# A change to a kernel

A Trainium2 kernel in raw Bass. Each change is traced through the code before it is run; then its result is given, and at the end why.

## The inputs

From the reference program:

~~~python
kernel_name = 'mk_seq_postln_d1_jaxref_r8_41ce86'
_drawn_inputs = setup_inputs
def setup_inputs(seed: int=0):
    np.random.seed(seed)
    _w = jnp.asarray
    def _L0_attn_setup():
        import jax, jax.numpy as jnp
        import numpy as np
        HEADS = 16
        DIM_HEAD = 64
        B, T, C = (4, 256, 128)
        def apply_rope(x):
            d = x.shape[-1]
            seq_len = x.shape[1]
            inv_freq = 1.0 / 10000.0 ** (jnp.arange(0, d, 2, dtype=jnp.float32) / d)
            pos = jnp.arange(seq_len, dtype=jnp.float32)
            ang = pos[:, None] * inv_freq[None, :]
            sin = jnp.sin(ang)[None]
            cos = jnp.cos(ang)[None]
            x1, x2 = (x[..., 0::2], x[..., 1::2])
            rot = jnp.stack([x1 * cos - x2 * sin, x1 * sin + x2 * cos], axis=-1)
            return rot.reshape(x.shape)
        key = jax.random.key(seed)
        ks = jax.random.split(key, 6)
        inner = HEADS * DIM_HEAD
        w = 0.02
        return {'x': jax.random.normal(ks[0], (B, T, C), dtype=jnp.float32), 'Wq': jax.random.normal(ks[1], (C, inner), dtype=jnp.float32) * w, 'Wk': jax.random.normal(ks[2], (C, inner), dtype=jnp.float32) * w, 'Wv': jax.random.normal(ks[3], (C, inner), dtype=jnp.float32) * w, 'Wo': jax.random.normal(ks[4], (inner, C), dtype=jnp.float32) * w, 'bo': jnp.zeros((C,), dtype=jnp.float32)}
    _L0_attn_in = _L0_attn_setup()
    def _L0_ffn_setup():
        import jax, jax.numpy as jnp
        import numpy as np
        B, S, H, E, K, I = (4, 256, 128, 8, 2, 512)
        GATE_EPS = 1e-06
        LN_EPS = 1e-05
        key = jax.random.key(seed)
        k0, k1, k2, k3 = jax.random.split(key, 4)
        x = jax.random.normal(k0, (B, S, H), jnp.float32)
        gate_w = jax.random.normal(k1, (E, H), jnp.float32) * np.float32(np.sqrt(2.0 / (H + E)))
        expert_bias = jnp.zeros((E,), jnp.float32)
        w_up = jax.random.normal(k2, (E, I, H), jnp.float32) * np.float32(np.sqrt(2.0 / (H + I)))
        w_down = jax.random.normal(k3, (E, H, I), jnp.float32) * np.float32(np.sqrt(2.0 / (H + I)))
        return {'x': x, 'gate_w': gate_w, 'expert_bias': expert_bias, 'w_up': w_up, 'w_down': w_down}
    _L0_ffn_in = _L0_ffn_setup()
    _d = {'L0_attn_x': _L0_attn_in['x'], 'L0_attn_Wq': _L0_attn_in['Wq'], 'L0_attn_Wk': _L0_attn_in['Wk'], 'L0_attn_Wv': _L0_attn_in['Wv'], 'L0_attn_Wo': _L0_attn_in['Wo'], 'L0_attn_bo': _L0_attn_in['bo'], 'L0_ffn_gate_w': _L0_ffn_in['gate_w'], 'L0_ffn_expert_bias': _L0_ffn_in['expert_bias'], 'L0_ffn_w_up': _L0_ffn_in['w_up'], 'L0_ffn_w_down': _L0_ffn_in['w_down']}
    _x0 = _d['L0_attn_x']
    _d['L0_attn_x'] = jax.random.normal(jax.random.fold_in(jax.random.key(seed), 1), (8, 512, 128), dtype=_x0.dtype)
    del _x0
    return _d
def setup_inputs(seed=0):
    import zlib
    import numpy as np
    out = dict(_drawn_inputs(seed))
    spreads = {'L0_attn_bo': (0.0, 0.1), 'L0_ffn_expert_bias': (0.0, 0.1)}
    factors = {'L0_attn_Wq': 8.0, 'L0_attn_Wk': 8.0}
    for name, (base, spread) in spreads.items():
        noise = np.random.default_rng([zlib.crc32(name.encode()), seed]).standard_normal(out[name].shape)
        drawn = base * np.exp(spread * noise) if base else spread * noise
        out[name] = jnp.asarray(drawn.astype(out[name].dtype))
    for name, factor in factors.items():
        out[name] = (out[name] * factor).astype(out[name].dtype)
    return out
~~~

## The kernel

This version passes the check below. Parts that the changes do not touch are left out, as marked.

~~~python
import concourse.bass as bass
from concourse import mybir
from contextlib import ExitStack
F32 = mybir.dt.float32
F32R = mybir.dt.float32r
ALU = mybir.AluOpType
ACT = mybir.ActivationFunctionType
AX = mybir.AxisListType
P = 128
B, T, C = 8, 512, 128
D = 64
HEADS = 16
PAIRS = HEADS // 2
E, I = 8, 512
QB = T // P
NT = B * QB
IB = I // P
UNITS = B * PAIRS
BLK = 2 * QB
ORDER = [(0, 3), (1, 3), (0, 2), (1, 2), (0, 0), (1, 0), (0, 1), (1, 1)]
GROUPS = [[3], [2, 0], [1]]
FIRST_OF = [0, 2, 6]
DONE_BY = [2, 6, 8]
VS = 4
VBLOCKS = B * PAIRS // VS * QB
K = 2
# ... lines 27 to 31 left out
ROW = C + 2
XT = 4
LN_EPS = 1e-5
SEED, LOGITS_READ, SHIFTED, CHOSEN, RANKS_READ, SLOTS, ROUTE = 5, 6, 8, 19, 24, 32, 32
HIGH_AT, SPLIT_AT = 1, 3
STATS_AT, NORM_AT, TURN_AT, LOGITS_AT, PICK_AT, CHOOSE_AT, PLACE_AT = 1, 2, 3, 4, 5, 6, 7
# ... lines 38 to 45 left out
def build_block(nc, xT_h, x_h, wqk_h, wv_h, wo_h, bo_h, cos_h, sin_h, gate_h, ebias_h, wup_h, wdown_h, xrows, yrows, out_h):
    ctx = ExitStack()
    with ctx:
# ... lines 49 to 54 left out
        ident = sb("ident", [P, P])
        causal = sb("causal", [P, T])
        cos_t = sb("cos_t", [P, T])
        sin_t = sb("sin_t", [P, T])
        bo_t = sb("bo_t", [P, C])
        gate_t = sb("gate_t", [P, E])
        ebias_t = sb("ebias_t", [P, E])
        order = sb("order", [P, E])
        before_t = sb("before_t", [P, P])
        ones_t = sb("ones_t", [P, P])
# ... lines 65 to 71 left out
        x_acc = sb("x_acc", [P, NT, C])
# ... lines 73 to 77 left out
        wo = [sb(f"wo{i}", [P, C]) for i in range(2)]
# ... lines 79 to 81 left out
        PT = [sb(f"PT{i}", [P, 2, QB, T]) for i in range(2)]
# ... lines 83 to 87 left out
        q_cos, q_rot, k_cos, k_rot = (sb(n, [P, T]) for n in ("q_cos", "q_rot", "k_cos", "k_rot"))
# ... lines 89 to 95 left out
        x1T = sb("x1T", [P, T])
        x_first = x1T
        lg, wt, w2, cc, slots_f = (sb(n, [P, QB, E]) for n in ("lg", "wt", "w2", "cc", "slots_f"))
# ... lines 99 to 102 left out
        before_n = sb("before_n", [P, QB + 1, E])
        next_row = before_n[:, 0, :]
        slot_f = sb("slot_f", [P, K, QB])
        slot = [sb(f"slot{i}", [P, K, QB], I32) for i in range(2)]
        pay = [sb(f"pay{i}", [P, QB, K, ROW]) for i in range(2)]
# ... lines 108 to 117 left out
        wdown = sb("wdown", [P, E * IB, C])
# ... lines 119 to 123 left out
        ys = [sb(f"ys{i}", [P, C]) for i in range(XT)]
        y_row = [sb(f"y_row{i}", [P, 1], I32) for i in range(XT)]
        y_weight = [sb(f"y_weight{i}", [P, 1]) for i in range(XT)]
        f_acc = Pr_all[:, :, :].rearrange("p b (n c) -> p (b n) c", c=C)
# ... lines 128 to 132 left out
        SB = [ps(f"SB{i}") for i in range(4)]
        TB = ps("TB", (P, 2, 512))
        AB = ps("AB")
        OB = ps("OB")
        def v_bank(block):
            return [SB[3][:, :], TB[:, 0, :], TB[:, 1, :], OB[:, :]][block]
        XB, HB, FB = [AB, SB[3]], SB[0:2], [OB, SB[2]]
# ... lines 140 to 148 left out
        q_proj, k_proj, v_proj = sem("q_proj"), sem("k_proj"), sem("v_proj")
        q_read, k_read = sem("q_read"), sem("k_read")
        q_mul, k_mul = sem("q_mul"), sem("k_mul")
        q_ready, k_ready, v_ready = sem("q_ready"), sem("k_ready"), sem("v_ready")
# ... lines 153 to 160 left out
        o_ready = sem("o_ready")
# ... lines 162 to 165 left out
        routed = sem("routed")
        refined, x1_ready = sem("refined"), sem("x1_ready")
        pay_copied, x1_kept = sem("pay_copied"), sem("x1_kept")
        x1_tr, x1T_ready = sem("x1_tr"), sem("x1T_ready")
        logits_done = sem("logits_done")
        gate_exp = sem("gate_exp")
        ranked = sem("ranked")
# ... lines 173 to 194 left out
        def y_buf(b):
            flat = PT[b // 4][:, :, :, :].rearrange("p h b q -> p (h b q)")
            n = QB * K * C
            return flat[:, (b % 4) * n:(b % 4 + 1) * n].rearrange("p (t c) -> p t c", t=QB)
        block = ctx.enter_context(nc.Block())
        def wait(eng, semaphore, count):
            if not isinstance(count, int) or count > 0:
                eng.wait_ge(semaphore, count)
        def last_batch(batch):
            return batch == B - 1
        def attention_units(emit):
            for u in range(UNITS):
                emit(u, u % 2, u % PAIRS, u // PAIRS, u == 0, u == UNITS - 1)
# ... lines 208 to 223 left out
        def _(sp):
            def attention_loads(u, p, n, batch, first, last):
                if first:
                    sp.dma_start(x_first[:, :], xT_h[:, 0:T]).then_inc(x0_in, 16)
                    for i in range(PAIRS // 2):
                        sp.dma_start(w_stage[i][:, :], wqk_h[:, i * 4 * P:(i + 1) * 4 * P]).then_inc(wqk_in[i], 16)
                        if i == 0:
                            for dst, src in ((cos_t, cos_h), (sin_t, sin_h), (bo_t, bo_h), (gate_t, gate_h), (ebias_t, ebias_h)):
                                sp.dma_start(dst[:, :], src).then_inc(consts_in, 16)
                            sp.dma_start(wv[:, :], wv_h).then_inc(wv_in, 16)
                if n == 0 and not last_batch(batch):
                    wait(sp, x_high, batch)
                    wait(sp, x_split, batch)
# ... lines 237 to 239 left out
                wait(sp, y_done, u - 1)
# ... lines 241 to 243 left out
                if isinstance(u, int) and u == 1:
# ... lines 245 to 247 left out
                if n == TURN_AT and batch > 0:
                    copy_rows(batch - 1)
            def copy_rows(b):
                sp.wait_ge(x1_ready, (QB + 1) * (b + 1))
                sp.dma_start(pay[b % 2][:, :, 1, 0:C], pay[b % 2][:, :, 0, 0:C]).then_inc(pay_copied, 16)
                sp.dma_start(x_acc[:, b * QB:b * QB + QB, :], pay[b % 2][:, :, 0, 0:C]).then_inc(x1_kept, 16)
            attention_units(attention_loads)
            sp.wait_ge(pv_done, UNITS)
# ... lines 256 to 266 left out
            def tile_loads(t, s, first, last):
                wait(sp, x_tr, t - XT + 1)
                wait(sp, meta_taken, t - XT + 1)
# ... lines 270 to 284 left out
        def _(pool):
            nc.gpsimd.memset(ident[:, :], 0.0).then_inc(pool_set, 1)
# ... lines 287 to 290 left out
            nc.gpsimd.memset(before_t[:, :], 1.0).then_inc(pool_set, 1)
            nc.gpsimd.memset(ones_t[:, :], 1.0).then_inc(pool_set, 1)
# ... lines 293 to 299 left out
            nc.gpsimd.affine_select(out=before_t[:, :], in_=before_t[:, :], compare_op=ALU.is_gt, fill=0.0,
                                    base=0, pattern=[[1, P]], channel_multiplier=-1).then_inc(pool_set, 1)
            nc.gpsimd.affine_select(out=ident[:, :], in_=ident[:, :], compare_op=ALU.not_equal, fill=1.0,
# ... lines 303 to 306 left out
            def rotate_q(u, p):
                pool.wait_ge(q_read, u + 1)
                nc.gpsimd.tensor_tensor(q_rot[:, :], q_rot[:, :], sin_t[:, :], ALU.mult).then_inc(q_mul, 1)
                wait(pool, scored, BLK * (u - 1))
                pool.wait_ge(q_mul, u + 1)
                nc.gpsimd.tensor_tensor(qT[p][:, :], q_cos[:, :], q_rot[:, :], ALU.add).then_inc(q_ready, 1)
            def rotate_k(u, p):
                pool.wait_ge(k_read, u + 1)
                nc.gpsimd.tensor_tensor(k_rot[:, :], k_rot[:, :], sin_t[:, :], ALU.mult).then_inc(k_mul, 1)
                wait(pool, scored, BLK * (u - 1))
                pool.wait_ge(k_mul, u + 1)
                nc.gpsimd.tensor_tensor(kT[p][:, :], k_cos[:, :], k_rot[:, :], ALU.add).then_inc(k_ready, 1)
# ... lines 319 to 329 left out
            def norm_x1(b):
                pool.wait_ge(routed, ROUTE * b + SEED)
                wait(pool, rows_sent[b % 2], 16 * QB * K * (b // 2))
                for i in range(NEWTON):
                    done = NEWTON * 4 * b + 4 * i
                    wait(pool, refined, done)
                    nc.gpsimd.tensor_tensor(root_t[:, :], rstd[:, :], rstd[:, :], ALU.mult).then_inc(refined, 1)
                    pool.wait_ge(refined, done + 1)
                    nc.gpsimd.tensor_tensor(root_t[:, :], root_t[:, :], var_eps[:, :], ALU.mult).then_inc(refined, 1)
                    pool.wait_ge(refined, done + 2)
                    nc.gpsimd.tensor_scalar(root_t[:, :], root_t[:, :], -0.5, 1.5, ALU.mult, ALU.add).then_inc(refined, 1)
                    pool.wait_ge(refined, done + 3)
                    nc.gpsimd.tensor_tensor(rstd[:, :], rstd[:, :], root_t[:, :], ALU.mult).then_inc(refined, 1)
                pool.wait_ge(refined, NEWTON * 4 * (b + 1))
                for i in range(QB):
                    nc.gpsimd.tensor_scalar(pay[b % 2][:, i, 0, 0:C], x_acc[:, b * QB + i, :], mv[:, i, 0:1], rstd[:, i:i + 1],
                                            ALU.subtract, ALU.mult).then_inc(x1_ready, 1)
                nc.gpsimd.tensor_copy(pay[b % 2][:, :, :, C + 1], row_id[:, b * QB:b * QB + QB, :]).then_inc(x1_ready, 1)
            def rows_ready(b):
                pool.wait_ge(routed, ROUTE * b + SLOTS)
                pool.wait_ge(pay_copied, 16 * (b + 1))
            def send_row(b, choice):
                i, k = choice // K, choice % K
                nc.gpsimd.indirect_dma_start(
                    out=xrows, out_offset=bass.IndirectOffsetOnAxis(ap=slot[b % 2][:, k, i:i + 1], axis=0),
                    in_=pay[b % 2][:, i, k, :], in_offset=None).then_inc(rows_sent[b % 2], 16)
# ... lines 356 to 396 left out
            def sum_choices(b):
                y = y_buf(b)
                pool.wait_ge(y_in[b], 16)
                nc.gpsimd.tensor_tensor(f_acc[:, QB * b:QB * b + QB, :], y[:, :, 0:C], y[:, :, C:K * C],
                                        ALU.add).then_inc(y_summed, 1)
            def norm_last(b):
                i = QB * b + QB - 1
                pool.wait_ge(factors_ready, scaled(1, b))
                nc.gpsimd.tensor_scalar(f_acc[:, i, :], f_acc[:, i, :], mv2[:, 1, i, 0:1], rstd2[:, 1, i:i + 1],
                                        ALU.subtract, ALU.mult).then_inc(last_normed, 1)
            for k in range(3):
                sum_choices(k)
            for k in range(2, B + 2):
                if k + 1 < B:
                    sum_choices(k + 1)
                norm_last(k - 2)
        @block.tensor
        def _(pe):
            def project(bank, n, which, batch):
                at = (n % 2) * 2 * P + which * P
                if isinstance(batch, int) and batch == 0:
                    return nc.tensor.matmul(bank[:, :], w_stage[n // 2][:, at:at + P], x_first[:, :], start=True, stop=True)
                high, low = (wqk[:, n // 2, i, at:at + P] for i in range(2))
                nc.tensor.matmul(bank[:, :], high, x_hi[batch % 2][:, :], start=True, stop=False)
                nc.tensor.matmul(bank[:, :], low, x_hi[batch % 2][:, :], start=False, stop=False)
                return nc.tensor.matmul(bank[:, :], high, x_lo[batch % 2][:, :], start=False, stop=True)
            def project_q(u, n, batch):
                if isinstance(batch, int) and batch == 0:
                    pe.wait_ge(wqk_in[n // 2], 16)
                    pe.wait_ge(x0_in, 16)
# ... lines 427 to 442 stand in the diff
                tokens = slice(i * P, i * P + P)
                pairs = slice(group % 2 * VS * P, (group % 2 + 1) * VS * P)
                if bank is None:
                    bank = AB[:, :]
                    pe.wait_ge(k_read, block - QB + 2)
                if group < 3:
                    x = x_first
                    if block == 0:
                        pe.wait_ge(wv_in, 16)
                    if group == 2:
                        x = x_next
                        pe.wait_ge(x_next_in, 16)
                    last = nc.tensor.matmul(bank, x[:, tokens], wv[:, pairs], start=True, stop=True)
                else:
                    if i == 0:
                        pe.wait_ge(x_split, group // 2)
                        pe.wait_ge(wv_split, 2)
                    high, low = x_hi[group // 2 % 2][:, tokens], x_lo[group // 2 % 2][:, tokens]
                    nc.tensor.matmul(bank, high, wv_parts[:, 0, pairs], start=True, stop=False)
                    nc.tensor.matmul(bank, high, wv_parts[:, 1, pairs], start=False, stop=False)
                    last = nc.tensor.matmul(bank, low, wv_parts[:, 0, pairs], start=False, stop=True)
                last.then_inc(v_proj, 1)
            def score(u, p, group):
                for i, qb in enumerate(GROUPS[group]):
                    at = 3 * P * i
                    for h in range(2):
                        half = slice(D * h, D * h + D)
                        nc.tensor.matmul(SB[2 * (group % 2) + h][:, at:at + (qb + 1) * P], qT[p][half, qb * P:qb * P + P],
                                         kT[p][half, 0:(qb + 1) * P], start=True, stop=True).then_inc(scored, 1)
            def transpose(u, p, group):
                pe.wait_ge(exped, BLK * u + DONE_BY[group])
                if group == 2:
                    wait(pe, y_read, 2 * u - 1)
                else:
                    wait(pe, pt_ready, 3 * u + (group if group else -1))
                for i, qb in enumerate(GROUPS[group]):
                    for h in range(2):
                        j = ORDER.index((h, qb))
                        for kb in range(qb + 1):
                            if group == 2:
                                bank = SB[2][:, (2 * h + kb) * P:(2 * h + kb + 1) * P]
                            else:
                                bank = TB[:, h, (3 * i + kb) * P:(3 * i + kb + 1) * P]
                            last = nc.tensor.transpose(bank, Pr[j][:, kb * P:kb * P + P], ident[:, :])
                last.then_inc(transposed, 1)
# ... lines 488 to 493 stand in the diff
                    for h in range(2):
                        last = nc.tensor.matmul(OB[D * h:D * h + D, kb * P:T], V[:, u // VS % 2, kb, u % VS * P + D * h:u % VS * P + D * h + D],
                                                PT[p][:, h, kb, kb * P:T], start=(kb == QB - 1), stop=(kb == 0),
                                                skip_group_check=True)
                last.then_inc(pv_done, 1)
            def project_out(u, p):
                pe.wait_ge(wo_in[p], 16 * (u // 2 + 1))
                pe.wait_ge(o_ready, u + 1)
                for i in range(QB):
                    for h in range(2):
                        half = slice(D * h, D * h + D)
                        last = nc.tensor.matmul(SB[2 + h][:, i * P:i * P + P], OT[p][half, i * P:i * P + P],
                                                wo[p][half, :], start=True, stop=True)
# ... lines 507 to 529 stand in the diff
                    project_k(0, 0, 0, SB[2])
                    project_q(1, 1, 0)
                    for block in range(QB):
                        project_v(block, v_bank(block))
                    pe.wait_ge(pool_set, POOL_SET)
                following = ((n + 1) % PAIRS, batch + 1 if n == PAIRS - 1 else batch)
                second = ((n + 2) % PAIRS, batch + 1 if n >= PAIRS - 2 else batch)
                pe.wait_ge(q_ready, u + 1)
                pe.wait_ge(k_ready, u + 1)
                wait(pe, maxed, BLK * u)
# ... lines 540 to 555 stand in the diff
                    pe.wait_ge(v_ready, QB)
                else:
                    wait(pe, y_read, 2 * (u - 1))
                    pe.wait_ge(pt_ready, 3 * u)
                score(u, p, 1)
                pe.wait_ge(maxed, BLK * u + DONE_BY[0])
# ... lines 562 to 576 stand in the diff
            attention_units(attention)
            u = UNITS - 1
            for group in (1, 2):
                transpose(u, 1, group)
            attend(u, 1, PAIRS - 1)
            pe.wait_ge(pt_ready, 3 * u + 3)
            pe.wait_ge(y_read, 2 * u)
            project_out(u, 1)
            transpose_x1(B - 1, UNITS)
            logits(B - 1, UNITS)
            pe.wait_ge(routed, ROUTE * (B - 1) + LOGITS_READ)
            rank(B - 1, UNITS)
            def transpose_x(t, s):
                p = s % 2
                pe.wait_ge(xt_in[s], 16 * (t // XT + 1))
                nc.tensor.transpose(XB[p][:, 0:P], xt[s][:, 0:C], ident[:, :]).then_inc(x_tr, 1)
            def up(t, s):
                p = s % 2
                pe.wait_ge(w_ready, t + 1)
                pe.wait_ge(xT_ready, t + 1)
                for ib in range(IB):
                    last = nc.tensor.matmul(HB[p][:, ib * P:ib * P + P], w_tile[p][:, ib * P:ib * P + P], xT[p][:, :],
                                            start=True, stop=True)
                last.then_inc(up_done, 1)
            def down(t, s, e):
                p = s % 2
                pe.wait_ge(gelu_done, t + 1)
                wait(pe, y_ready, t - 1)
                for ib in range(IB):
                    last = nc.tensor.matmul(FB[p][:, 0:C], hT[p][:, ib * P:ib * P + P],
# ... lines 607 to 611 left out
            def ffn(t, s, first, last):
                if first:
                    pe.wait_ge(tables_ready, 1)
                    pe.wait_ge(w_in, 32)
                    pe.wait_ge(routed, ROUTE * B)
                    pe.wait_ge(y_read, 2 * UNITS)
                    pe.wait_ge(v_ready, VBLOCKS)
# ... lines 619 to 628 left out
        def _(act):
            def copy_v(block, bank=None):
                group, i = block // QB, block % QB
                act.wait_ge(v_proj, block + 1)
                if i == 0:
                    wait(act, pv_done, VS * (group - 1))
                nc.scalar.activation(V[:, group % 2, i, :], AB[:, :] if bank is None else bank, ACT.Copy).then_inc(v_ready, 1)
            def exp(u, p, j):
                g, (h, qb) = BLK * u + j, ORDER[j]
                group = [qb in members for members in GROUPS].index(True)
                act.wait_ge(maxed, g + 1)
                if j == FIRST_OF[group]:
                    wait(act, transposed, 3 * (u - 1) + group + 1)
                if j == 0:
                    wait(act, inverted, u - 1)
                n = (qb + 1) * P
                nc.scalar.activation(Pr[j][:, 0:n], Sm[j], ACT.Exp, bias=nmax[:, j:j + 1], scale=-1.0,
                                     accum_out=rsum[p][:, h * QB + qb:h * QB + qb + 1]).then_inc(exped, 1)
            def copy_pt(u, p, group):
                act.wait_ge(transposed, 3 * u + group + 1)
                if group == 0:
                    wait(act, pv_done, u - 1)
                for i, qb in enumerate(GROUPS[group]):
                    if group == 2:
                        source = SB[2][:, :].rearrange("k (h b q) -> k h b q", h=2, q=P)
                    else:
                        source = TB[:, :, 3 * P * i:(3 * i + qb + 1) * P].rearrange("k h (b q) -> k h b q", q=P)
                    last = nc.scalar.activation(PT[p][:, :, 0:qb + 1, qb * P:qb * P + P], source, ACT.Copy)
                last.then_inc(pt_ready, 1)
            def copy_o(u, p):
                act.wait_ge(pv_done, u + 1)
                wait(act, y_done, u - 1)
# ... lines 661 to 667 stand in the diff
            def attention(u, p, n, batch, first, last):
                if first:
                    for block in range(QB):
                        copy_v(block, v_bank(block))
                else:
                    copy_pt(u - 1, 1 - p, 1)
                    copy_pt(u - 1, 1 - p, 2)
                exp(u, p, 0)
                exp(u, p, 1)
                if not first:
                    copy_o(u - 1, 1 - p)
                if n == HIGH_AT and not last_batch(batch):
                    act.wait_ge(x_next_in, 16 * (batch + 1))
                    wait(act, k_proj, PAIRS * batch)
                    nc.scalar.activation(x_hi[(batch + 1) % 2][:, :], x_next[:, :], ACT.Copy).then_inc(x_high, 1)
                exp(u, p, 2)
                if u < VBLOCKS - QB:
                    copy_v(QB + u)
                exp(u, p, 3)
                copy_pt(u, p, 0)
                exp(u, p, 4)
                exp(u, p, 5)
                if batch > 0 and n == TURN_AT:
                    copy_x1T(batch - 1)
                exp(u, p, 6)
                exp(u, p, 7)
# ... lines 694 to 696 left out
            u = UNITS - 1
# ... lines 698 to 703 left out
            def copy_xT(t, s):
                act.wait_ge(x_tr, t + 1)
                nc.scalar.activation(xT[s % 2][:, :], XB[s % 2][:, 0:P], ACT.Copy).then_inc(xT_ready, 1)
# ... lines 707 to 715 left out
                of = slice(QB * b, QB * b + QB)
                act.wait_ge(var2, gathered(n, b))
                nc.scalar.activation(sd2[:, n, of], mv2[:, n, of, 1], ACT.Sqrt, bias=eps_t[:, 0:1]).then_inc(root2, 1)
            def norm2_of(n, b):
                act.wait_ge(factors_ready, scaled(n, b))
                for i in range(QB * b, QB * b + QB - n):
                    last = nc.scalar.activation(f_acc[:, i, :], f_acc[:, i, :], ACT.Identity,
                                                bias=shift2[:, n, i:i + 1], scale=rstd2[:, n, i:i + 1])
                last.then_inc(normed2, 1)
            for k in range(B + 2):
                if k < B:
                    root2_of(0, k)
                if k >= 2:
                    norm2_of(1, k - 2)
                if k < B:
                    norm2_of(0, k)
                if 1 <= k <= B:
                    root2_of(1, k - 1)
        @block.vector
        def _(dve):
            steps = [0]
            def done(ins):
                steps[0] += 1
                ins.then_inc(chain, 1)
                dve.wait_ge(chain, steps[0])
            swap = [i ^ 1 for i in range(32)]
# ... lines 742 to 749 stand in the diff
                nc.vector.tensor_tensor(k_cos[:, :], AB[:, :], cos_t[:, :], ALU.mult)
                nc.vector.stream_shuffle(k_rot[:, :], AB[:, :], swap).then_inc(k_read, 1)
            def first_k():
                dve.wait_ge(k_proj, 1)
                nc.vector.tensor_tensor(k_cos[:, :], SB[2][:, :], cos_t[:, :], ALU.mult)
                nc.vector.stream_shuffle(k_rot[:, :], SB[2][:, :], swap).then_inc(k_read, 1)
                dve.wait_ge(k_read, 1)
                nc.vector.tensor_tensor(k_rot[:, :], k_rot[:, :], sin_t[:, :], ALU.mult).then_inc(k_mul, 1)
                dve.wait_ge(k_mul, 1)
                nc.vector.tensor_tensor(kT[0][:, :], k_cos[:, :], k_rot[:, :], ALU.add).then_inc(k_ready, 1)
            def mask_max(u, j):
                h, qb = ORDER[j]
                group = [qb in members for members in GROUPS].index(True)
                n, at = (qb + 1) * P, 3 * P * GROUPS[group].index(qb)
                dve.wait_ge(scored, BLK * u + (DONE_BY[group] if len(GROUPS[group]) > 1 else j + 1))
                wait(dve, exped, BLK * (u - 1) + j + 1)
                nc.vector.tensor_tensor_reduce(out=Sm[j], in0=SB[2 * (group % 2) + h][:, at:at + n], in1=causal[:, T - n:T],
                                               scale=-0.125, scalar=HUGE, op0=ALU.add, op1=ALU.min,
                                               accum_out=nmax[:, j:j + 1]).then_inc(maxed, 1)
            def scale_y(u, p):
                dve.wait_ge(exped, BLK * (u + 1))
                wait(dve, y_read, 2 * u)
                nc.vector.reciprocal(rinv[:, :], rsum[p][:, :]).then_inc(inverted, 1)
                dve.wait_ge(inverted, u + 1)
                dve.wait_ge(y_done, u + 1)
                if u == 0:
                    dve.wait_ge(x_set, QB)
                for h in range(2):
                    if h == 1:
                        dve.wait_ge(y_read, 2 * u + 1)
                    for i in range(QB):
                        tile = x_tile(u // PAIRS, i)
                        last = nc.vector.scalar_tensor_tensor(
                            out=tile, in0=SB[2 + h][:, i * P:i * P + P], scalar=rinv[:, h * QB + i:h * QB + i + 1], in1=tile,
                            op0=ALU.mult, op1=ALU.add)
                    last.then_inc(y_read, 1)
            def over_e(t):
                return t[:, :].unsqueeze(2).to_broadcast([P, QB, E])
            def over_t(t):
                return t[:, :].unsqueeze(1).to_broadcast([P, QB, E])
            def normalize(b):
                dve.wait_ge(y_read, 2 * PAIRS * (b + 1))
                wait(dve, x1_ready, (QB + 1) * b)
                for i in range(QB):
                    last = nc.vector.bn_stats(st[:, i, :], x_tile(b, i))
                last.then_inc(routed, 1)
                dve.wait_ge(routed, ROUTE * b + 1)
                for i in range(QB):
                    last = nc.vector.bn_aggr(mv[:, i, :], st[:, i, :])
                last.then_inc(routed, 1)
                dve.wait_ge(routed, ROUTE * b + 2)
                nc.vector.tensor_scalar(var_eps[:, :], mv[:, :, 1], LN_EPS, None, ALU.add).then_inc(routed, 1)
                dve.wait_ge(routed, ROUTE * b + 3)
                nc.vector.tensor_scalar(half_bits[:, :], var_eps[:, :].bitcast(I32), 1, None,
                                        ALU.arith_shift_right).then_inc(routed, 1)
                dve.wait_ge(routed, ROUTE * b + 4)
                nc.vector.tensor_scalar(rstd[:, :].bitcast(I32), half_bits[:, :], -1.0, ROOT_SEED, ALU.mult,
                                        ALU.add).then_inc(routed, 1)
# ... lines 808 to 814 stand in the diff
                nc.vector.tensor_reduce(best[:, k, :], placed[:, k, :, :], AX.X, ALU.max).then_inc(routed, 1)
                dve.wait_ge(routed, ROUTE * b + step + 1)
                nc.vector.tensor_tensor(chosen[:, k, :, :], over_t(order), best[:, k, :].unsqueeze(2).to_broadcast([P, QB, E]),
                                        ALU.is_equal).then_inc(routed, 1)
            def pick_first(b):
                dve.wait_ge(routed, ROUTE * b + 6)
                nc.vector.tensor_reduce(m1[:, :], lg[:, :, :], AX.X, ALU.max).then_inc(routed, 1)
                dve.wait_ge(routed, ROUTE * b + 7)
                wait(dve, gate_exp, b)
                nc.vector.tensor_tensor(lg[:, :, :], lg[:, :, :], over_e(m1), ALU.subtract).then_inc(routed, 1)
                dve.wait_ge(routed, ROUTE * b + 8)
                nc.vector.scalar_tensor_tensor(out=placed[:, 0, :, :], in0=lg[:, :, :], scalar=0.0, in1=over_t(order),
                                               op0=ALU.is_equal, op1=ALU.mult).then_inc(routed, 1)
                first_of(b, 9, 0)
            def pick_second(b):
                dve.wait_ge(routed, ROUTE * b + 11)
                dve.wait_ge(gate_exp, b + 1)
                nc.vector.tensor_reduce(s1[:, :], wt[:, :, :], AX.X, ALU.add).then_inc(routed, 1)
                nc.vector.scalar_tensor_tensor(out=w2[:, :, :], in0=chosen[:, 0, :, :], scalar=-2.0, in1=wt[:, :, :],
                                               op0=ALU.mult, op1=ALU.add).then_inc(routed, 1)
                dve.wait_ge(routed, ROUTE * b + 13)
                nc.vector.tensor_reduce(m2[:, :], w2[:, :, :], AX.X, ALU.max).then_inc(routed, 1)
                dve.wait_ge(routed, ROUTE * b + 14)
                nc.vector.tensor_tensor(w2[:, :, :], w2[:, :, :], over_e(m2), ALU.is_equal).then_inc(routed, 1)
                dve.wait_ge(routed, ROUTE * b + 15)
                nc.vector.tensor_tensor(placed[:, 1, :, :], w2[:, :, :], over_t(order), ALU.mult).then_inc(routed, 1)
                first_of(b, 16, 1)
                dve.wait_ge(routed, ROUTE * b + 18)
                nc.vector.tensor_tensor(cc[:, :, :], chosen[:, 0, :, :], chosen[:, 1, :, :], ALU.add).then_inc(routed, 1)
            def read_ranks(b):
                dve.wait_ge(ranked, b + 1)
# ... lines 846 to 855 stand in the diff
                nc.vector.scalar_tensor_tensor(out=den[:, :], in0=s1[:, :], scalar=GATE_EPS, in1=m2[:, :],
                                               op0=ALU.mult, op1=ALU.add).then_inc(routed, 1)
                nc.vector.tensor_tensor(placed[:, :, :, :], chosen[:, :, :, :],
                                        slots_f[:, :, :].unsqueeze(1).to_broadcast([P, K, QB, E]), ALU.mult).then_inc(routed, 1)
                dve.wait_ge(routed, ROUTE * b + 26)
                nc.vector.tensor_scalar(den[:, :], den[:, :], 1.0, None, ALU.add).then_inc(routed, 1)
                dve.wait_ge(routed, ROUTE * b + 27)
                nc.vector.tensor_reduce(slot_f[:, :, :], placed[:, :, :, :], AX.X, ALU.add).then_inc(routed, 1)
                dve.wait_ge(routed, ROUTE * b + 28)
                wait(dve, rows_sent[b % 2], 16 * QB * K * (b // 2))
                nc.vector.reciprocal(pay[b % 2][:, :, 0, C], den[:, :]).then_inc(routed, 1)
                dve.wait_ge(routed, ROUTE * b + 29)
                nc.vector.tensor_copy(slot[b % 2][:, :, :], slot_f[:, :, :]).then_inc(routed, 1)
                dve.wait_ge(routed, ROUTE * b + 30)
                nc.vector.tensor_tensor(pay[b % 2][:, :, 1, C], pay[b % 2][:, :, 0, C], m2[:, :], ALU.mult).then_inc(routed, 1)
            def attention(u, p, n, batch, first, last):
                if first:
                    dve.wait_ge(consts_in, 16 * 5)
                    rope_q(0)
                    first_k()
                    rope_q(1)
                    nc.vector.memset(eps_t[:, :], LN_EPS).then_inc(eps_set, 1)
                    dve.wait_ge(pool_set, POOL_SET)
                mask_max(u, 0)
                mask_max(u, 1)
                if batch > 0:
# ... lines 882 to 885 left out
                    if n == CHOOSE_AT:
# ... lines 887 to 891 left out
                for j in range(2, BLK):
                    mask_max(u, j)
                    if u == 1 and j < 2 + QB:
                        dve.wait_ge(x_in, 16)
                        part = x_acc[:, (j - 2) * NT // QB:(j - 1) * NT // QB, :]
                        nc.vector.tensor_tensor(part, part, bo_t[:, :].unsqueeze(1).to_broadcast([P, NT // QB, C]),
                                                ALU.add).then_inc(x_set, 1)
                if not (last_batch(batch) and n >= PAIRS - 2):
                    rope_q(u + 2)
                if batch > 0 and n == LOGITS_AT:
                    read_logits(batch - 1)
                if batch > 0 and n == CHOOSE_AT:
# ... lines 904 to 907 left out
            scale_y(UNITS - 1, 1)
# ... lines 909 to 914 left out
            dve.wait_ge(routed, ROUTE * B)
            nc.vector.tensor_copy(pad_at[:, :], before_n[0:1, 0, :]).then_inc(pads_ready, 1)
            done(nc.vector.tensor_tensor(count[:, :], next_row, region[:, :], ALU.subtract))
            done(nc.vector.tensor_scalar(tiles_of[:, :], count[:, :], 1.0 / P, (P / 2 - 0.5) / P, ALU.mult, ALU.add))
            done(nc.vector.tensor_scalar(tiles_of[:, :], tiles_of[:, :], MAGIC, None, ALU.add))
            done(nc.vector.tensor_scalar(tiles_of[:, :], tiles_of[:, :], -MAGIC, None, ALU.add))
            done(nc.vector.memset(start[:, :], 0.0))
            done(nc.vector.tensor_copy(sums[0][:, :], tiles_of[:, :]))
            for n, k in enumerate((1, 2, 4)):
                src, dst = sums[n % 2], (sums[1] if n % 2 == 0 else sums[0]) if k < 4 else start[:, 1:E + 1]
                nc.vector.tensor_copy(dst[:, 0:k], src[:, 0:k])
                done(nc.vector.tensor_tensor(dst[:, k:E], src[:, k:E], src[:, 0:E - k], ALU.add))
# ... lines 927 to 931 left out
            done(nc.vector.tensor_reduce(exp_f[:, :], past[:, :, :], AX.X, ALU.add))
            done(nc.vector.tensor_scalar(exp_f[:, :], exp_f[:, :], -1.0, None, ALU.add))
            nc.vector.tensor_copy(tile_expert[:, :], exp_f[:, :])
            done(nc.vector.tensor_tensor(past[:, :, :], past[:, :, :], by_expert(start), ALU.mult))
            done(nc.vector.tensor_reduce(row_f[:, :], past[:, :, :], AX.X, ALU.max))
            done(nc.vector.tensor_tensor(row_f[:, :], tile_no[:, :], row_f[:, :], ALU.subtract))
            done(nc.vector.tensor_scalar(row_f[:, :], row_f[:, :], float(P), float(-SPARE), ALU.mult, ALU.add))
            done(nc.vector.scalar_tensor_tensor(out=row_f[:, :], in0=exp_f[:, :], scalar=float(REGION), in1=row_f[:, :],
                                                op0=ALU.mult, op1=ALU.add))
            done(nc.vector.tensor_scalar(ok_f[:, :], tile_no[:, :], start[0:1, E:E + 1], None, ALU.is_lt))
            done(nc.vector.tensor_tensor(row_f[:, :], row_f[:, :], ok_f[:, :], ALU.mult))
            done(nc.vector.tensor_scalar(row_f[:, :], row_f[:, :], float(SPARE), None, ALU.add))
            nc.vector.tensor_copy(tile_row[:, :], row_f[:, :]).then_inc(tables_ready, 1)
            def take_meta(t, s):
                wait(dve, ys_sent[s], 16 * (t // XT))
                dve.wait_ge(xt_in[s], 16 * (t // XT + 1))
                nc.vector.tensor_tensor(y_row[s][:, :], xt[s][:, C + 1:C + 2], pad_id[:, bass.ds(t, 1)], ALU.max)
                nc.vector.tensor_copy(y_weight[s][:, :], xt[s][:, C:C + 1]).then_inc(meta_taken, 1)
            def take_expert(t, s):
                e = dve.value_load(tile_expert[0:1, bass.ds(t, 1)], min_val=0, max_val=E - 1)
                wait(dve, up_done, t - 1)
# ... lines 953 to 963 left out
            def weight_y(t, s):
                dve.wait_ge(meta_taken, t + 1)
                dve.wait_ge(down_done, t + 1)
                nc.vector.tensor_scalar(ys[s][:, :], FB[s % 2][:, 0:C], y_weight[s][:, :], None, ALU.mult).then_inc(y_ready, 1)
# ... lines 968 to 983 left out
            def shift(n, b):
                of = slice(QB * b, QB * b + QB)
                dve.wait_ge(root_inverted, scaled(n, b))
                nc.vector.scalar_tensor_tensor(out=shift2[:, n, of], in0=mv2[:, n, of, 0], scalar=-1.0,
                                               in1=rstd2[:, n, of], op0=ALU.mult, op1=ALU.mult).then_inc(factors_ready, 1)
            def twice_x1(b):
                part = f_acc[:, QB * b:QB * b + QB, :]
                dve.wait_ge(normed2, scaled(0, b))
                nc.vector.scalar_tensor_tensor(out=part, in0=x_acc[:, QB * b:QB * b + QB, :], scalar=2.0, in1=part,
                                               op0=ALU.mult, op1=ALU.add).then_inc(x1_twice, 1)
# ... lines 994 to 1025 left out
def kernel(**inputs):
# ... lines 1027 to 1031 left out
    x = a["attn_x"].reshape(B * T, C)
    wqk = np.stack([a[f"attn_W{n}"].reshape(C, PAIRS, P) for n in "qk"], axis=2)
    arrays = {
        "xT": x.T,
        "x": x,
        "wqk": wqk.reshape(C, PAIRS * 2 * P),
        "wv": a["attn_Wv"],
        "wo": a["attn_Wo"],
        "bo": np.broadcast_to(a["attn_bo"], (P, C)),
# ... lines 1041 to 1044 left out
        "wup": a["ffn_w_up"].reshape(E * I, C).T,
        "wdown": a["ffn_w_down"].reshape(E, C, IB, P).transpose(3, 0, 2, 1).reshape(P, E * IB, C),
# ... lines 1047 to 1051 left out
    args.append(nc.dram_tensor("yrows", (Y0 + B * T * K, C), F32, kind="Internal").ap())
    out = nc.dram_tensor("out_0", (B * T, C), F32, kind="ExternalOutput").ap()
    build_block(nc, *args, out)
    r = run_bass_kernel_spmd(nc, [arrays], core_ids=[0])
    return r.results[0]["out_0"].reshape(B, T, C)
~~~

## The check

Each version is built for the chip and then run in the instruction-level simulator with its race detector on. The run must end, and the outputs must be finite and agree with the reference within bounds. A version can fail by a data race, a semaphore race, a deadlock, NaN or inf, wrong values, a read of memory that it has not written, or a refusal by the build. The simulator fills memory that was never written with NaN and refuses most reads of bytes that still belong to an earlier tile.

## Change 1, to the kernel above

~~~diff
--- before.py
+++ after.py
@@ -427,16 +427,26 @@
                 elif n == 0:
                     pe.wait_ge(w_split, PAIRS // 2)
                     pe.wait_ge(x_split, batch)
-                if isinstance(u, int) and u == 1:
+                bank = AB
+                if u == 1:
                     pe.wait_ge(q_read, 1)
-                elif 1 < u < 2 + VBLOCKS - QB:
-                    wait(pe, v_ready, QB + u - 1)
-                elif u > 1:
-                    pe.wait_ge(k_read, u)
-                project(AB, n, 0, batch).then_inc(q_proj, 1)
+                elif u == 2:
+                    bank = OB
+                    pe.wait_ge(v_ready, QB)
+                elif u > 2:
+                    bank = OB
+                    pe.wait_ge(o_ready, u - 2)
+                project(bank, n, 0, batch).then_inc(q_proj, 1)
+            def ab_free(u):
+                if u <= VBLOCKS - QB:
+                    pe.wait_ge(v_ready, QB + u)
+                else:
+                    pe.wait_ge(k_read, min(u + 1, UNITS))
             def project_k(u, n, batch, bank=AB):
-                if bank is AB:
-                    pe.wait_ge(q_read, u + 1)
+                if u == 1:
+                    pe.wait_ge(q_read, 2)
+                elif bank is AB:
+                    ab_free(u - 1)
                 project(bank, n, 1, batch).then_inc(k_proj, 1)
             def project_v(block, bank=None):
                 group, i = block // QB, block % QB
@@ -488,6 +498,7 @@
             def attend(u, p, n):
                 pe.wait_ge(v_ready, QB * (u // VS + 1))
                 wait(pe, o_ready, u)
+                pe.wait_ge(q_read, min(u + 3, UNITS))
                 for kb in reversed(range(QB)):
                     if kb > 0:
                         pe.wait_ge(pt_ready, 3 * u + QB - kb)
@@ -507,23 +518,23 @@
                 last.then_inc(y_done, 1)
             def transpose_x1(b, outputs):
                 pe.wait_ge(x1_ready, (QB + 1) * (b + 1))
-                pe.wait_ge(o_ready, outputs)
+                ab_free(outputs)
                 for i in range(QB):
-                    last = nc.tensor.transpose(OB[:, i * P:i * P + P], pay[b % 2][:, i, 0, 0:C], ident[:, :])
+                    last = nc.tensor.transpose(AB[:, i * P:i * P + P], pay[b % 2][:, i, 0, 0:C], ident[:, :])
                 last.then_inc(x1_tr, 1)
             def logits(b, outputs):
                 pe.wait_ge(x1T_ready, b + 1)
-                pe.wait_ge(o_ready, outputs)
+                ab_free(outputs)
                 for i in range(QB):
-                    last = nc.tensor.matmul(OB[:, i * E:i * E + E], x1T[:, i * P:i * P + P], gate_t[:, :],
+                    last = nc.tensor.matmul(AB[:, i * E:i * E + E], x1T[:, i * P:i * P + P], gate_t[:, :],
                                             start=True, stop=True)
                 last.then_inc(logits_done, 1)
             def rank(b, outputs):
                 pe.wait_ge(routed, ROUTE * b + CHOSEN)
-                pe.wait_ge(o_ready, outputs)
+                ab_free(outputs)
                 flat = cc[:, :, :].rearrange("p n e -> p (n e)")
-                nc.tensor.matmul(OB[:, 0:QB * E], before_t[:, :], flat, start=True, stop=True)
-                nc.tensor.matmul(OB[:, QB * E:2 * QB * E], ones_t[:, :], flat, start=True, stop=True).then_inc(ranked, 1)
+                nc.tensor.matmul(AB[:, 0:QB * E], before_t[:, :], flat, start=True, stop=True)
+                nc.tensor.matmul(AB[:, QB * E:2 * QB * E], ones_t[:, :], flat, start=True, stop=True).then_inc(ranked, 1)
             def attention(u, p, n, batch, first, last):
                 if first:
                     project_q(0, 0, 0)
@@ -540,16 +551,16 @@
                 score(u, p, 0)
                 if not first:
                     transpose(u - 1, 1 - p, 1)
+                    transpose(u - 1, 1 - p, 2)
+                if batch > 0 and n == TURN_AT + 1:
+                    pe.wait_ge(x1T_ready, batch)
+                if batch > 0 and n == LOGITS_AT + 1:
+                    pe.wait_ge(routed, ROUTE * (batch - 1) + LOGITS_READ)
+                if batch > 0 and n == CHOOSE_AT + 1:
+                    pe.wait_ge(routed, ROUTE * (batch - 1) + RANKS_READ)
                 if not last:
                     project_k(u + 1, *following)
                 if not first:
-                    transpose(u - 1, 1 - p, 2)
-                    if batch > 0 and n == TURN_AT + 1:
-                        pe.wait_ge(x1T_ready, batch)
-                    if batch > 0 and n == LOGITS_AT + 1:
-                        pe.wait_ge(routed, ROUTE * (batch - 1) + LOGITS_READ)
-                    if batch > 0 and n == CHOOSE_AT + 1:
-                        pe.wait_ge(routed, ROUTE * (batch - 1) + RANKS_READ)
                     attend(u - 1, 1 - p, (n - 1) % PAIRS)
                 if first:
                     pe.wait_ge(k_read, 1)
@@ -562,15 +573,15 @@
                 score(u, p, 2)
                 if u < VBLOCKS - QB:
                     project_v(QB + u)
-                if batch > 0 and n == TURN_AT:
-                    transpose_x1(batch - 1, u)
-                if batch > 0 and n == LOGITS_AT:
-                    logits(batch - 1, u)
-                if batch > 0 and n == CHOOSE_AT:
-                    rank(batch - 1, u)
-                transpose(u, p, 0)
                 if not (last_batch(batch) and n >= PAIRS - 2):
                     project_q(u + 2, *second)
+                if batch > 0 and n == TURN_AT:
+                    transpose_x1(batch - 1, u + 1)
+                if batch > 0 and n == LOGITS_AT:
+                    logits(batch - 1, u + 1)
+                if batch > 0 and n == CHOOSE_AT:
+                    rank(batch - 1, u + 1)
+                transpose(u, p, 0)
                 if not first:
                     pe.wait_ge(maxed, BLK * u + DONE_BY[1])
                     project_out(u - 1, 1 - p)
@@ -661,7 +672,7 @@
                 nc.scalar.activation(OT[p][:, :], OB[:, :], ACT.Copy).then_inc(o_ready, 1)
             def copy_x1T(b):
                 act.wait_ge(x1_tr, b + 1)
-                nc.scalar.activation(x1T[:, :], OB[:, :], ACT.Copy).then_inc(x1T_ready, 1)
+                nc.scalar.activation(x1T[:, :], AB[:, :], ACT.Copy).then_inc(x1T_ready, 1)
             def exp_logits(b):
                 act.wait_ge(routed, ROUTE * b + SHIFTED)
                 nc.scalar.activation(wt[:, :, :], lg[:, :, :], ACT.Exp).then_inc(gate_exp, 1)
@@ -742,8 +753,9 @@
             def rope_q(u):
                 dve.wait_ge(q_proj, u + 1)
                 wait(dve, q_ready, u)
-                nc.vector.tensor_tensor(q_cos[:, :], AB[:, :], cos_t[:, :], ALU.mult)
-                nc.vector.stream_shuffle(q_rot[:, :], AB[:, :], swap).then_inc(q_read, 1)
+                bank = AB if u < 2 else OB
+                nc.vector.tensor_tensor(q_cos[:, :], bank[:, :], cos_t[:, :], ALU.mult)
+                nc.vector.stream_shuffle(q_rot[:, :], bank[:, :], swap).then_inc(q_read, 1)
             def rope_k(u):
                 dve.wait_ge(k_proj, u + 1)
                 wait(dve, k_ready, u)
@@ -808,7 +820,7 @@
             def read_logits(b):
                 dve.wait_ge(routed, ROUTE * b + 5)
                 dve.wait_ge(logits_done, b + 1)
-                nc.vector.tensor_tensor(lg[:, :, :], OB[:, 0:QB * E].rearrange("p (n e) -> p n e", e=E), over_t(ebias_t),
+                nc.vector.tensor_tensor(lg[:, :, :], AB[:, 0:QB * E].rearrange("p (n e) -> p n e", e=E), over_t(ebias_t),
                                         ALU.add).then_inc(routed, 1)
             def first_of(b, step, k):
                 dve.wait_ge(routed, ROUTE * b + step)
@@ -846,10 +858,10 @@
                 for i in range(QB):
                     dve.wait_ge(routed, ROUTE * b + 19 + i)
                     at = (QB + i) * E
-                    nc.vector.tensor_tensor(before_n[:, i + 1, :], before_n[:, i, :], OB[:, at:at + E], ALU.add).then_inc(routed, 1)
+                    nc.vector.tensor_tensor(before_n[:, i + 1, :], before_n[:, i, :], AB[:, at:at + E], ALU.add).then_inc(routed, 1)
                 dve.wait_ge(routed, ROUTE * b + 23)
                 nc.vector.tensor_tensor(slots_f[:, :, :], before_n[:, 0:QB, :],
-                                        OB[:, 0:QB * E].rearrange("p (n e) -> p n e", e=E), ALU.add).then_inc(routed, 1)
+                                        AB[:, 0:QB * E].rearrange("p (n e) -> p n e", e=E), ALU.add).then_inc(routed, 1)
             def place_rows(b):
                 dve.wait_ge(routed, ROUTE * b + 24)
                 nc.vector.tensor_copy(next_row, before_n[:, QB, :]).then_inc(routed, 1)
~~~

### Trace

1. Hunks in order.
- `project_q`: bank AB for u 0, 1; OB from u 2; waits become `v_ready` QB (u 2) and `o_ready` u-2.
- New `ab_free(u)`: `v_ready` QB+u if u <= 60, else `k_read` min(u+1, 64). VBLOCKS = 8*8//4*4 = 64, so VBLOCKS-QB = 60.
- `project_k`: `q_read` 2 for u 1, else `ab_free(u-1)` when the bank is AB.
- `attend`: adds `q_read` min(u+3, 64).
- `transpose_x1`, `logits`, `rank`: OB to AB, `o_ready` replaced by `ab_free(outputs)`.
- PE `attention`: transpose group 2 and three routing waits move before `project_k(u+1)`.
- PE `attention`: `project_q(u+2)`, then routing with `u+1`, then `transpose(u, p, 0)`.
- `copy_x1T`, `read_logits`, `read_ranks` read AB; `rope_q` reads OB from u 2.

2. PE order in unit u: score 0, transpose(u-1,1), transpose(u-1,2), routing waits, project_k(u+1) to AB, attend(u-1) to OB, score 1, score 2, project_v(4+u) to AB, project_q(u+2) to OB, routing to AB, transpose(u,0), project_out(u-1). No space changes; all operands keep engine and memory kind.

3. Is OB overwritten before it is read? Writers alternate: attend(u-1), project_q(u+2), attend(u).
- project_q(u+2) waits `o_ready` >= u, the completion of copy_o(u-1), the reader of attend(u-1). Unit 1: project_q(3) waits 1. Unit 61: project_q(63) waits 61.
- Unit 0: project_q(2) waits `v_ready` 4; block 3 sat in `v_bank(3)` = OB and copy_v(3) gives the fourth increment.
- attend(u) waits `q_read` u+3, the `stream_shuffle` of rope_q(u+2). attend(0): 3; attend(61): 64 = rope_q(63); attend(62), attend(63): 64. The `tensor_tensor` read comes before the shuffle on the same queue, which the Trainium skill (PSUM — Partial Sum Buffer) gives as strict FIFO for VectorE.
- rope_q waits `q_proj` u+1, copy_o waits `pv_done` u+1. ScalarE and VectorE reads of OB are separated by those PE writes. Closed by the two waits.

4. Is AB overwritten before it is read by project_k or project_v?
- project_k(1) waits `q_read` 2, rope_q(1), the last AB query.
- project_k(u+1) calls `ab_free(u)`: `v_ready` 4+u is copy_v of block 3+u, written in unit u-1. Unit 1: 5; unit 60: 64, block 63.
- Unit 61: `ab_free(61)` waits `k_read` 62, rope_k(61), the reader of the previous k in AB (unit 60 has no project_v). Unit 62: 63.
- project_v(4+u) waits `k_read` block-QB+2 = u+2, rope_k(u+1). That matches.

5. Routing writers. In unit u they call `ab_free(u+1)`: `v_ready` 5+u is copy_v(4+u), which follows rope_k(u+1) through project_v. Unit 11: 16; unit 59 (batch 7, n 3): `ab_free(60)` = 64. Unit 60 (n 4): `k_read` 62 = rope_k(61). Unit 62 (n 6): `k_read` 64. The routing readers are awaited before the next project_k: `x1T_ready` batch at n 4, `LOGITS_READ` at n 5, `RANKS_READ` at n 7. Step 24 of `routed` is the `slots_f` read. Project_v follows project_k in the same unit, so each is covered. The first-kind order holds inside the loop.

6. Tail. `transpose_x1(7, 64)`: `ab_free(64)` waits `k_read` 64. The last AB reader before it is read_ranks(6), awaited in unit 63 (n 7). `logits(7, 64)` waits `x1T_ready` 8, the copy out of AB. `rank` has `LOGITS_READ` of batch 7 and CHOSEN. The ffn start writes `XB[0]` = AB after `pe.wait_ge(routed, ROUTE * B)`, which covers read_ranks(7). It writes `FB[0]` = OB, whose last reader copy_o(63) was awaited by project_out(63) with `o_ready` 64, so the removed `o_ready` wait leaves no gap.

7. Moved transpose(u-1,2) writes SB[2] after `y_read` 2(u-1)-1, as before. It only passes project_k(u+1), which uses AB. Does `y_read` depend on project_k(u+1)? For u 2 it needs `y_read` 1, scale_y(0), after project_out(0) in PE unit 1. On DVE, scale_y(u-2) runs in unit u-1. The placing of scale_y and rope_k lies in left-out lines 882 to 891 and 904 to 907.

8. That placing matters for a cycle. PE in unit u now waits for `y_read` 2u-3 before project_k(u+1). If DVE issued rope_k(u+1) before scale_y(u-2), it would block on `k_proj` u+2. The tail has only `scale_y(UNITS - 1, 1)` printed, with lines 904 to 907 just before it. PE's score(u,1) waits `y_read` 2(u-1), scale_y(u-2) complete, and project_out(u-1) comes last in PE unit u. So scale_y(u-1) can run no earlier than the end of DVE unit u, after mask_max(u,5). For u 63, lines 904 to 907 must hold scale_y(62) or it stands in the loop. Four lines hold `read_ranks` and little more; the order cannot be read from printed lines, and nothing printed shows the cycle.

9. Cycles on printed lines.
- attend(u-1) needs rope_q(u+1), issued at the end of DVE unit u-1. It needs `q_proj` u+2 (PE unit u-1) and `q_ready` u+1 (rotate_q(u), also required at the top of PE unit u, depending on `scored` 8(u-1)). It can be met.
- project_q(u+2) needs copy_o(u-1): ACT unit u, after exp 0, 1, needing `pv_done` u and `y_done` u-2, all earlier in PE.
- Routing needs copy_v(4+u): ACT after exp(u,2), before copy_pt(u,0). exp 2 needs `maxed` after score 1. The x_hi copy before it waits on `k_proj` PAIRS*batch, long met. So copy_v runs without transpose(u,0).
- At n 4 PE waits `x1T_ready` before project_k: copy_x1T in ACT unit u-1 follows copy_pt(u-1,0) and exp 4, 5, all fed by PE unit u-1.
- At n 5 and 7, read_logits and read_ranks come in DVE unit u-1, after mask_max(u-1,7) and any rope_q(u+1). PE has already waited `maxed` 8u. If rope_k(u+1) is in DVE unit u, it comes after them.
- rank at n 6 waits CHOSEN before transpose(u,0) as before; project_q now comes earlier, which only frees rope_q.

10. Unit 0: project_k(1) waits for rope_q(1), which DVE issues before mask_max(0,0); project_q(1) needed only `q_read` 1. No cycle.

11. PSUM flags: OB's query projection opens with `start=True`; attend starts at kb 3 with `start=True` per head half, clearing the bits, so columns first written at lower kb overwrite. Routing matmuls on AB are all `start=True, stop=True`. Stale data does not enter.

12. Semaphore ambiguity: `v_ready`, `o_ready` come from ACT only, `q_read`, `k_read` from DVE only, in order, so each count names one instruction.

13. Weighing. Every AB and OB handover has a matching wait, and the printed lines form no cycle. The riskiest new access is attend overwriting the query in OB, closed by `pe.wait_ge(q_read, min(u + 3, UNITS))`. The open point is the unseen DVE order of rope_k and scale_y from step 8, which could give a deadlock. The forecast is a pass.

Verdict before the run: it passes the check (chance of passing: 77 in 100).

### Result

The version passed the check.

## Why change 1 passed

A near version deadlocked:

~~~text
DeadlockException: Deadlock detected!
simulate(): machine quiescent with 27 timeline(s) still parked — deadlock:
  core 0 I-13501: parked on SemWait { wait: SyncWait { sync_type: semaphore, id: 148, ant_name: Some("logits_done"), wait_mode: sem_ge_imm, wait_value: Some(8), wait_reg: None }, receive_overhead_ns: 7 }
  core 0 I-1747: parked on SemWait { wait: SyncWait { sync_type: semaphore, id: 141, ant_name: Some("routed"), wait_mode: sem_ge_imm, wait_value: Some(256), wait_reg: None }, receive_overhead_ns: 8 }
[cut]
~~~

From that version to this one:

~~~diff
--- before.py
+++ after.py
@@ -442,5 +442,5 @@
                     pe.wait_ge(v_ready, QB + u)
                 else:
-                    pe.wait_ge(k_read, u + 1)
+                    pe.wait_ge(k_read, min(u + 1, UNITS))
             def project_k(u, n, batch, bank=AB):
                 if u == 1:
~~~

The change moves the routing results into AB and guards the routing writers, and `project_k` from u 2 on, with `ab_free`. The weakest call is in the tail, where the unchanged lines `transpose_x1(B - 1, UNITS)`, `logits(B - 1, UNITS)` and `rank(B - 1, UNITS)` pass 64 as `outputs`. Since 64 > VBLOCKS - QB = 60, `ab_free` waits on `k_read`.

`k_read` gains one increment per key projection: `first_k` for unit 0 and `rope_k` for units 1 to 63 (its calls stand in left-out lines; TensorE issues 64 key projections), so it ends at 64. The rule comes from the code: a wait must not exceed the total of its increments. `min(u + 1, UNITS)` holds the wait at 64. Inside the loop the largest call is `ab_free(63)` from `rank` in unit 62, which is also 64.

The near version waited for 65, so TensorE would stop in the tail's `transpose_x1`. The printed part of the message does not name that wait, but it fits: I-13501 waits for `logits_done` 8, likely `read_logits` of batch 7, whose `logits` matmul comes after the stall. I-1747 waits for `routed` 256 = ROUTE * B, which needs batch 7's routing.

The OB handover rests on `pe.wait_ge(q_read, min(u + 3, UNITS))` and `o_ready` u - 2; no version without them is shown.

On a chip. No chip run of this version is shown, and a pass in the simulator leaves that open.

The trace in hindsight. Steps 3 to 6 decided it; step 6 computed `ab_free(64)` as `k_read` 64, the clamp the near version lacked. One count in step 9 invites a recount: "depending on `scored` 8(u-1)" beside `q_ready` u+1 for rope_q(u+1). `rope_q` waits `q_ready` equal to its own argument, so u+1 is rotate_q(u) and 8(u-1) matches; recounted, it stands. Steps 7 and 8 rested on left-out lines for the VectorE order of `rope_k` and `scale_y`, and step 8 inferred part of it. The pass settles that this order forms no cycle in the simulator. Step 13 ranked the `q_read` wait in `attend` as riskiest and did not name the tail clamp.

To carry over. When a new wait helper is reached from unchanged epilogue calls that pass a one-past-the-end index such as UNITS, evaluate its count there and compare it with the total increments of that semaphore.
